# A change to a kernel

A Trainium2 kernel in Tile for eight cores. Each change is traced through the code before it is run; then its result is given, and at the end why.

## The inputs

From the reference program:

~~~python
kernel_name = 'mk_conv_seq_d1_conv_nchw256_86b073'
~~~

The reference program's inputs, by name, type and shape, before any split over the cores:

~~~text
x: bfloat16 [32, 256, 56, 56]
L0_conv_w1: bfloat16 [128, 128, 3, 3]
L0_conv_w2: bfloat16 [128, 128, 3, 3]
L0_conv_bn1_gamma: bfloat16 [128]
L0_conv_bn1_beta: bfloat16 [128]
L0_conv_bn1_mean: bfloat16 [128]
L0_conv_bn1_var: bfloat16 [128]
L0_conv_bn2_gamma: bfloat16 [128]
L0_conv_bn2_beta: bfloat16 [128]
L0_conv_bn2_mean: bfloat16 [128]
L0_conv_bn2_var: bfloat16 [128]
L0_conv_move0_bias: bfloat16 [128]
L0_conv_move1_bias: bfloat16 [128]
~~~

## The kernel

This version passes the check below.

~~~python
from concourse import mybir, bass
from concourse.libnrt import PhysicalAddress, logical_to_physical_core_id
from concourse.kernels.custom_comms.operand import get_peer_info
from concourse.masks import make_identity
BF = mybir.dt.bfloat16
F32 = mybir.dt.float32
OP = mybir.AluOpType
ACTF = mybir.ActivationFunctionType
EPS = 1e-5
NI = 4
HW = 56 * 56
CH = HW // 2
NCHUNK = 7 + 3 * NI
SLOTS = 4
ROWS = 7
G = 56 // ROWS
N = ROWS * 56
def input_shard_spec():
    return {}
def addr(arm, lg):
    return PhysicalAddress.from_phys(
        logical_to_physical_core_id(lg, arm.node_id_4), node_id=arm.node_id_4
    )
def kernel(tc, ins, outs):
    nc = tc.nc
    out = outs[0]
    x = ins["x"]
    ov = out.rearrange("(s k) (j f) h w -> k f j s (h w)", k=NI, f=4)
    pid = nc.sync.partition_id()
    root = pid == 0
    with (
        tc.sbuf_pool(name="const", bufs=1) as cst,
        tc.sbuf_pool(name="data", bufs=1) as dat,
        tc.sbuf_pool(name="work", bufs=3) as wk,
        tc.sbuf_pool(name="landp", bufs=SLOTS) as lp,
        tc.psum_pool(name="ps", bufs=5) as pp,
        tc.psum_pool(name="pss", bufs=1) as pss,
    ):
        A = [dat.tile([128, HW], BF, name=f"a{k}") for k in range(NI)]
        X2 = [[dat.tile([128, CH], BF, name=f"x2{k}{h}") for h in range(2)] for k in range(NI)]
        PU = [[dat.tile([128, CH], BF, name=f"pu{k}{h}") for h in range(2)] for k in range(NI // 2)]
        BA = [dat.tile([128, 58, 58], BF, name=f"ba{k}") for k in range(2)]
        BX = [dat.tile([128, 58, 58], BF, name=f"bx{k}") for k in range(2)]
        FA = dat.tile([128, HW], BF, name="fa")
        FX = dat.tile([128, CH], BF, name="fx")
        ident = cst.tile([128, 128], BF, name="ident")
        make_identity(nc, ident[:])
        prm = cst.tile([8, 128], BF, name="prm")
        prb = cst.tile([2, 128], BF, name="prb")
        pub = cst.tile([128, 2], BF, name="pub")
        w1r = cst.tile([128, 1152], BF, name="w1r")
        w2r = cst.tile([128, 1152], BF, name="w2r")
        xf = x.rearrange("b c h w -> b c (h w)")
        worker, feeder = pid != 0, pid == 1
        apid = nc.scalar.partition_id()
        aworker = apid != 0
        gfeeder = nc.gpsimd.partition_id() == 1
        def own(k, lo, hi, p=pid):
            return xf[bass.ds(p * NI + k, 1), lo:hi, :].rearrange("o c f -> (o c) f")
        def half(h):
            return slice(CH * h, CH * h + CH)
        def load_pu(i, h, b, q=nc.sync, p=pid, **kw):
            q.dma_start(
                out=PU[i][h][64 * b : 64 * b + 64, :], in_=own(2 * i + b, 192, 256, p)[:, half(h)], **kw
            )
        def load_x2(k, q=nc.sync, p=pid, **kw):
            for h in range(2):
                q.dma_start(out=X2[k][h][64:128, :], in_=own(k, 128, 192, p)[:, half(h)], **kw)
        def vec(n):
            return ins["L0_conv_" + n].rearrange("(o c) -> o c", o=1)
        bu0 = ins["L0_conv_move0_bias"].rearrange("(c o) -> c o", o=1)[64:128]
        bo1 = ins["L0_conv_move1_bias"].rearrange("(c t) -> c t", t=2)[:, 1:2]
        w2v = ins["L0_conv_w2"].rearrange("(j t) i h w -> t j (i h w)", t=2)
        def bias_pu(i, h):
            p = PU[i][h][:]
            nc.vector.tensor_scalar(p, p, pubf[:, 0:1], pubf[:, 1:2], OP.add, OP.add)
        def bias_x2(k, h):
            p = X2[k][h][64:128, :]
            nc.vector.tensor_scalar(p, p, b0x, None, OP.add)
        def border(t):
            nc.vector.memset(t[:, 0:1, :], 0.0)
            nc.vector.memset(t[:, 57:58, :], 0.0)
            nc.vector.memset(t[:, 1:57, 0:1], 0.0)
            nc.vector.memset(t[:, 1:57, 57:58], 0.0)
        pubf = cst.tile([128, 2], F32, name="pubf")
        def signs1():
            wb = cst.tile([128, 9, 128], BF, name="wb")
            i = w1r[:].rearrange("p (c k) -> p k c", k=9)
            nc.vector.tensor_scalar(wb[:], i, 0.0, 0.5, OP.is_ge, OP.subtract)
            return wb
        def signs2(wb, k):
            o = wb[:].rearrange("p k (t j) -> p k t j", t=2)
            i = w2r[:].rearrange("p (j t k) -> p k t j", t=2, k=9)
            nc.vector.tensor_scalar(o[:, k], i[:, k], 0.0, 0.5, OP.is_ge, OP.subtract)
        def turn(wb):
            pt = pss.tile([128, 2, 8, 128], BF, name="pt")
            ptf = pt[:].rearrange("p a b c -> p (a b) c")
            for k in range(9):
                nc.tensor.transpose(ptf[:, k], wb[:, k], ident[:])
            return ptf
        def copy_out(ptf, nm):
            wT = cst.tile([128, 9, 128], BF, name=f"wT{nm}")
            nc.vector.tensor_copy(wT[:, 0:5], ptf[:, 0:5])
            nc.scalar.copy(wT[:, 5:9], ptf[:, 5:9])
            return wT
        def binarize(dst, src, r0, r1):
            nc.vector.tensor_scalar(
                dst[:, 1 + r0 : 1 + r1, 1:57],
                src.rearrange("p (h w) -> p h w", w=56),
                0.0, 0.5, OP.is_ge, OP.subtract,
            )
        def binarize_a(k, h):
            binarize(BA[k % 2], A[k][:, half(h)], 28 * h, 28 * h + 28)
        b0x = b1e = s1 = c1 = s2 = c2 = hi1 = lo1 = w1T = w2T = None
        def conv(wT, src, g):
            ps = pp.tile([128, ROWS, 56], F32, name="ps")
            for k in range(9):
                dy, dx = divmod(k, 3)
                nc.tensor.matmul(
                    ps[:], lhsT=wT[:, k], rhs=src[:, ROWS * g + dy : ROWS * g + dy + ROWS, dx : dx + 56],
                    start=(k == 0), stop=(k == 8),
                )
            return ps
        gp = nc.gpsimd
        SYNC = mybir.DependencyInfo(mybir.DependencyClass.Sync, mybir.DependencyReason.DATA)
        def route(src, dst):
            i = get_peer_info(src, dst)
            return i.peer_pid, i.peer_routing_id, i.peer_dma_mask
        def arms():
            for arm in gp.switch_core_id(n=256):
                r = arm.logical % 8
                yield arm, r, [addr(arm, arm.logical - r + q) for q in range(8)]
        def signal(sem, local, arm, to, release):
            p, rid, mask = route(arm.pa, to)
            gp.remote_sem_update(sem, local, p, rid, mask & -mask, release=release)
        def transfer(dst, src, sem, local, arm, to):
            p, rid, mask = route(arm.pa, to)
            gp.remote_dma(dst, src, sem, local, p, rid, mask)
            return mask.bit_count()
        def top_up(sem, n):
            if n:
                gp.sem_inc(sem, n)
        slots = []
        told, outs_, now, issued, seen = (
            tc.alloc_semaphore(n) for n in ("told", "out", "now", "issued", "seen")
        )
        ends = {told: 0, outs_: 0}
        def credit():
            i = len(slots)
            land = lp.tile([128, 7, CH], BF, name="land")
            cr = tc.alloc_semaphore(f"credit{i}")
            slots.append((land, cr))
            ends[told] += 7
            with tc.tile_critical(name=f"credit{i}", done={(now, 1): [land[:]]}):
                gp.clobber_nop([gp.lower_ap(land[:])])
                gp.sem_inc(now, 1)
                for arm, r, peers in arms():
                    if r == 0:
                        for q in range(1, 8):
                            signal(cr, told, arm, peers[q], [land[:]])
                    else:
                        top_up(told, 7)
        stores = []
        def store(land, parts):
            done = []
            for dst, src in parts:
                d = nc.sync.dma_start(out=dst, in_=src, cond=root)
                if len(stores) >= 2:
                    for e in stores[-2]:
                        tc.add_manual_dep(d.ins, e.ins.name, SYNC)
                done.append(d)
            stores.append(done)
        sent = [0]
        def send(tile, pieces, parts, credits=0):
            i = sent[0]
            sent[0] += 1
            while len(slots) < credits:
                credit()
            if i == len(slots):
                slots.append((lp.tile([128, 7, CH], BF, name="land"), None))
            land, cr = slots[i]
            got = tc.alloc_semaphore(f"got{i}")
            out_ = outs_
            n = len(pieces)
            ends[out_] += 16 * n
            with tc.tile_critical(
                name=f"send{i}", done={(issued, 1): [land[:], tile[:]]}
            ):
                gp.clobber_nop([gp.lower_ap(land[:])])
                gp.keepalive_nop([gp.lower_ap(src) for _, _, src in pieces])
                for arm, r, peers in arms():
                    if r:
                        if cr is not None:
                            gp.wait_ge(cr, 1)
                        m = 0
                        for p0, p1, src in pieces:
                            w = src.shape[-1]
                            m += transfer(land[p0:p1, r - 1, 0:w], src, got, out_, arm, peers[0])
                        top_up(out_, 16 * n - m)
                        top_up(got, 80 * n)
                    else:
                        top_up(out_, 16 * n)
                gp.sem_inc(issued, 1)
            with tc.tile_critical(name=f"arrived{i}", done={(seen, 1): [land[:]]}):
                nc.sync.clobber_nop([nc.sync.lower_ap(land[:])])
                nc.sync.wait_ge(got, 80 * n)
                nc.sync.sem_inc(seen, 1)
            store(land, parts(land))
        fsem = {}
        def fed_parts(k):
            if k == 0:
                return [(PU[1][h][:], FA[:, half(h)]) for h in range(2)] + [(w2r[:], w2r[:])]
            parts = [(A[k][:], FA[:])]
            return parts + [(X2[k][h][64:128, :], FX[64 * h : 64 * h + 64, :]) for h in range(2)]
        def fed_tiles(k):
            if k == 0:
                return [PU[1][0][:], PU[1][1][:], w2r[:]]
            return [A[k][:], X2[k][0][:], X2[k][1][:]]
        def feed(k):
            got, out_, done = (tc.alloc_semaphore(f"f{n}{k}") for n in ("got", "out", "issued"))
            fsem[k] = got, out_
            parts = fed_parts(k)
            with tc.tile_critical(name=f"feed{k}", done={(done, 1): fed_tiles(k) + [FA[:], FX[:]][: 1 + (k > 0)]}):
                gp.clobber_nop([gp.lower_ap(d) for d, _ in parts])
                gp.keepalive_nop([gp.lower_ap(d) for _, d in parts])
                for arm, r, peers in arms():
                    if r == 1:
                        assert 48 == sum(transfer(d, f, got, out_, arm, peers[0]) for d, f in parts)
                    else:
                        top_up(out_, 48)
                    if r:
                        top_up(got, 48)
                gp.sem_inc(done, 1)
        def fed(k):
            met = tc.alloc_semaphore(f"fed{k}")
            with tc.tile_critical(name=f"fed{k}", done={(met, 1): fed_tiles(k)}):
                gp.clobber_nop([gp.lower_ap(d) for d, _ in fed_parts(k)])
                gp.wait_ge(fsem[k][0], 48)
                gp.sem_inc(met, 1)
        def stage(k):
            if k == 0:
                for h in range(2):
                    for b in range(2):
                        nc.sync.dma_start(
                            out=FA[64 * b : 64 * b + 64, half(h)], in_=xf[2 + b, 192:256, half(h)], cond=feeder
                        )
                return
            free = tc.alloc_semaphore(f"free{k}")
            with tc.tile_critical(name=f"free{k}", done={(free, 1): [FA[:], FX[:]]}):
                gp.clobber_nop([gp.lower_ap(t[:]) for t in (FA, FX)])
                gp.wait_ge(fsem[k - 1][1], 48)
                gp.sem_inc(free, 1)
            gp.dma_start(out=FA[:], in_=xf[k, 0:128, :], cond=gfeeder)
            for h in range(2):
                gp.dma_start(
                    out=FX[64 * h : 64 * h + 64, :], in_=xf[k, 128:192, half(h)], cond=gfeeder
                )
        def load(k):
            nc.sync.dma_start(out=A[k][:], in_=own(k, 0, 128), cond=worker)
            load_x2(k, cond=worker)
        def st(dst, src):
            nc.sync.dma_start(out=dst, in_=src, cond=root)
        def send_p(i, h, c0, c1_, credits=0):
            cs = slice(CH * h + c0, CH * h + c1_)
            def parts(land):
                return [
                    (ov[2 * i + b, 3][:, 1:, cs], land[64 * b : 64 * b + 64, :, 0 : c1_ - c0])
                    for b in range(2)
                ]
            send(PU[i][h], [(0, 128, PU[i][h][:, c0:c1_])], parts, credits)
        def own_p(i, h):
            for b in range(2):
                st(ov[2 * i + b, 3][:, 0, half(h)], PU[i][h][64 * b : 64 * b + 64, :])
        def send_q(k, credits):
            def parts(land):
                return [(ov[k, 1][:, 1:, half(h)], land[64 * h : 64 * h + 64]) for h in range(2)]
            a = A[k]
            send(a, [(64 * h, 64 * h + 64, a[64:128, half(h)]) for h in range(2)], parts, credits)
            st(ov[k, 1][:, 0, :], a[64:128, :])
        def send_r(k, h, credits):
            x2 = X2[k][h]
            def parts(land):
                return [(ov[k, 2 * q][:, 1:, half(h)], land[64 * q : 64 * q + 64]) for q in range(2)]
            send(x2, [(0, 128, x2[:])], parts, credits)
            for q in range(2):
                st(ov[k, 2 * q][:, 0, half(h)], x2[64 * q : 64 * q + 64, :])
        def evict(ps, s, c):
            t = wk.tile([128, N], F32, name="t")
            nc.scalar.activation(
                t[:], ps[:].rearrange("p h w -> p (h w)"), ACTF.Identity, bias=c[:], scale=s[:]
            )
            return t
        def conv1(k, hook=None, ready=()):
            a, bx = A[k], BX[k % 2]
            ready = list(ready)
            for g in range(G):
                cs = slice(N * g, N * g + N)
                x2 = X2[k][g // (G // 2)][:, N * (g % (G // 2)) : N * (g % (G // 2)) + N]
                t = evict(ready.pop(0) if ready else conv(w1T, BA[k % 2], g), s1, c1)
                nc.vector.tensor_tensor(a[:, cs], t[:], a[:, cs], OP.add)
                nc.vector.tensor_scalar(x2[0:64], a[0:64, cs], 1.0, -1.0, OP.min, OP.max)
                nc.vector.tensor_scalar(
                    a[64:128, cs], a[64:128, cs], hi1[64:128], lo1[64:128], OP.min, OP.max
                )
                binarize(bx, x2, ROWS * g, ROWS * g + ROWS)
                if hook:
                    hook(g)
        def conv2(k, credits, hook=None):
            bx = BX[k % 2]
            for g in range(G):
                x2 = X2[k][g // (G // 2)][:, N * (g % (G // 2)) : N * (g % (G // 2)) + N]
                t = evict(conv(w2T, bx, g), s2, c2)
                nc.vector.tensor_tensor(x2, t[:], x2, OP.add)
                nc.vector.tensor_scalar(x2, x2, 1.0, -1.0, OP.min, OP.max)
                if g == G // 2 - 1:
                    send_r(k, 0, credits[0])
                if hook:
                    hook(g)
            send_r(k, 1, credits[1])
        with tc.manual_schedule():
            nc.scalar.dma_start(
                out=w1r[:], in_=ins["L0_conv_w1"].rearrange("o i h w -> o (i h w)")
            )
            load_pu(0, 0, 0)
            load_pu(0, 0, 1, nc.scalar, apid)
            for h in range(2):
                nc.gpsimd.dma_start(out=pub[64 * h : 64 * h + 64, 0:1], in_=bu0)
                nc.gpsimd.dma_start(out=pub[64 * h : 64 * h + 64, 1:2], in_=bo1)
            for h in range(2):
                nc.sync.dma_start(out=A[0][:, half(h)], in_=own(0, 0, 128)[:, half(h)])
            for i, n in enumerate(["move0_bias", "move1_bias"]):
                nc.scalar.dma_start(out=prb[i : i + 1, :], in_=vec(n))
            def load_bn(m, base):
                for i, n in enumerate(["gamma", "beta", "mean", "var"]):
                    nc.gpsimd.dma_start(out=prm[base + i : base + i + 1, :], in_=vec(f"bn{m}_{n}"))
            load_bn(1, 0)
            load_pu(0, 1, 0)
            load_pu(0, 1, 1, nc.scalar, apid)
            border(BA[0])
            nc.vector.tensor_copy(pubf[:], pub[:])
            bias_pu(0, 0)
            wb1 = signs1()
            binarize_a(0, 0)
            w1T = copy_out(turn(wb1), "1")
            binarize_a(0, 1)
            load_x2(0, nc.scalar, apid)
            for t in range(2):
                nc.scalar.dma_start(out=w2r[64 * t : 64 * t + 64, :], in_=w2v[t], cond=aworker)
            own_p(0, 0)
            send_p(0, 0, 0, 392)
            for b in range(2):
                load_pu(1, 0, b, cond=worker)
            send_p(0, 0, 392, 784)
            load_bn(2, 4)
            bias_pu(0, 1)
            for b in range(2):
                load_pu(1, 1, b, cond=worker)
            send_p(0, 0, 784, CH)
            stage(0)
            load(1)
            own_p(0, 1)
            send_p(0, 1, 0, 784)
            load(2)
            feed(0)
            first = [conv(w1T, BA[0], g) for g in range(2)]
            pq = pss.tile([128, 6, 16], F32, name="pq")
            pr2 = prm[:].rearrange("r (j t) -> r t j", t=2)
            prb2 = prb[:].rearrange("r (j t) -> r t j", t=2)
            def columns(q, c0, rows, lo, hi):
                nc.tensor.matmul(
                    pq[0:64, q, c0 : c0 + rows], lhsT=lo, rhs=ident[0:rows, 0:rows], start=True, stop=True
                )
                nc.tensor.matmul(
                    pq[64:128, q, c0 : c0 + rows], lhsT=hi, rhs=ident[0:rows, 0:rows], start=True, stop=True
                )
            bl, bu, be, bo = prb[:, 0:64], prb[:, 64:128], prb2[:, 0], prb2[:, 1]
            for q, h in enumerate((bu, bo, bl, be)):
                columns(q, 0, 2, h, h)
            bv = cst.tile([128, 4, 2], F32, name="bv")
            nc.vector.tensor_copy(bv[:], pq[:, 0:4, 0:2])
            b0x, b1e = bv[64:128, 2, 0:1], bv[64:128, 3, 1:2]
            pq2 = pss.tile([128, 6, 16], F32, name="pq")
            pq = pq2
            columns(4, 0, 8, prm[:, 0:64], prm[:, 64:128])
            columns(5, 0, 8, pr2[:, 0], pr2[:, 1])
            pv = cst.tile([128, 2, 8], F32, name="pv")
            nc.vector.tensor_copy(pv[:], pq[:, 4:6, 0:8])
            sd = cst.tile([128, 2], F32, name="sd")
            for q in range(2):
                nc.vector.tensor_scalar(sd[:, q : q + 1], pv[:, q, 4 * q + 3 : 4 * q + 4], EPS, None, OP.add)
            nc.scalar.activation(sd[:], sd[:], ACTF.Sqrt)
            nc.vector.reciprocal(sd[:], sd[:])
            def bn_vectors(q, nm):
                inv = cst.tile([128, 1], F32, name=f"inv{nm}")
                s = cst.tile([128, 1], F32, name=f"s{nm}")
                c = cst.tile([128, 1], F32, name=f"c{nm}")
                gamma, beta, mean = (pv[:, q, 4 * q + i : 4 * q + i + 1] for i in range(3))
                nc.vector.tensor_tensor(inv[:], gamma, sd[:, q : q + 1], OP.mult)
                nc.vector.tensor_scalar(s[:], inv[:], 4.0, None, OP.mult)
                nc.vector.tensor_tensor(c[:], mean, inv[:], OP.mult)
                nc.vector.tensor_tensor(c[:], beta, c[:], OP.subtract)
                return s, c
            s1, c1 = bn_vectors(0, "1")
            s2, c2 = bn_vectors(1, "2")
            hi1 = cst.tile([128, 1], F32, name="hi1")
            lo1 = cst.tile([128, 1], F32, name="lo1")
            nc.vector.memset(hi1[0:64], 1.0)
            nc.vector.memset(lo1[0:64], -1.0)
            nc.vector.tensor_scalar(hi1[64:128], b1e, 1.0, None, OP.add)
            nc.vector.tensor_scalar(lo1[64:128], b1e, -1.0, None, OP.add)
            nc.vector.tensor_tensor(c1[64:128], c1[64:128], b1e, OP.add)
            border(BX[0])
            for h in range(2):
                bias_x2(0, h)
            send_p(0, 1, 784, CH, 5)
            load(3)
            fed(0)
            bias_pu(1, 0)
            send_p(1, 0, 0, CH, 6)
            own_p(1, 0)
            stage(1)
            wb2 = cst.tile([128, 9, 128], BF, name="wb2")
            turned = []
            def first_hook(g):
                if g == 5:
                    turned.append(copy_out(turn(wb2), "2"))
                if g == 1:
                    bias_pu(1, 1)
                    send_p(1, 1, 0, CH, 7)
                    own_p(1, 1)
                    feed(1)
                if g == 3:
                    border(BA[1])
                    border(BX[1])
                if g < 3:
                    for k in range(3 * g, 3 * g + 3):
                        signs2(wb2, k)
            def prepare(k):
                def hook(g):
                    if g in (2, 4):
                        binarize_a(k, g // 2 - 1)
                    if g in (5, 6):
                        bias_x2(k, g - 5)
                return hook
            conv1(0, first_hook, first)
            w2T = turned[0]
            send_q(0, 9)
            fed(1)
            stage(2)
            def second_hook(g):
                prepare(1)(g)
                if g == 5:
                    feed(2)
            conv2(0, (10, 11), second_hook)
            fed(2)
            stage(3)
            conv1(1, prepare(2))
            send_q(1, 12)
            feed(3)
            conv1(2)
            send_q(2, 13)
            fed(3)
            conv2(1, (14, 15), prepare(3))
            conv1(3)
            send_q(3, 17)
            conv2(2, (18, 19))
            conv2(3, (19, 19))
            fin = tc.alloc_semaphore("fin")
            with tc.tile_critical(name="fin", done={(fin, 1): [FA[:], FX[:]]}):
                gp.keepalive_nop([gp.lower_ap(FA[:]), gp.lower_ap(FX[:])])
                for sem, n in [*ends.items()] + [(fsem[k][1], 48) for k in fsem]:
                    gp.wait_ge(sem, n)
                gp.sem_inc(fin, 1)
~~~

## The check

Each version is built for the chip and then run in the instruction-level simulator with its race detector on. The run must end, and the outputs must be finite and agree with the reference within bounds. A version can fail by a data race, a semaphore race, a deadlock, NaN or inf, wrong values, a read of memory that it has not written, or a refusal by the build. The simulator fills memory that was never written with NaN and refuses most reads of bytes that still belong to an earlier tile. Tile gives a tile its slot at its first write; tiles of one tag take their slots in the order in which the code first writes them, while other ready work may be reordered; a deadlock over slots is found when the kernel is built.

## Change 1, to the kernel above

~~~diff
--- before.py
+++ after.py
@@ -53,8 +53,6 @@
         xf = x.rearrange("b c h w -> b c (h w)")
         worker, feeder = pid != 0, pid == 1
         apid = nc.scalar.partition_id()
-        aworker = apid != 0
-        gfeeder = nc.gpsimd.partition_id() == 1
         def own(k, lo, hi, p=pid):
             return xf[bass.ds(p * NI + k, 1), lo:hi, :].rearrange("o c f -> (o c) f")
         def half(h):
@@ -171,13 +169,11 @@
                 done.append(d)
             stores.append(done)
         sent = [0]
-        def send(tile, pieces, parts, credits=0):
+        def send(tile, pieces, parts):
             i = sent[0]
             sent[0] += 1
-            while len(slots) < credits:
+            while SLOTS <= len(slots) < min(i + 2, NCHUNK):
                 credit()
-            if i == len(slots):
-                slots.append((lp.tile([128, 7, CH], BF, name="land"), None))
             land, cr = slots[i]
             got = tc.alloc_semaphore(f"got{i}")
             out_ = outs_
@@ -207,25 +203,26 @@
                 nc.sync.sem_inc(seen, 1)
             store(land, parts(land))
         fsem = {}
+        def staged(k):
+            if k == 2:
+                return [A[3][:], X2[3][0][64:128, :], X2[3][1][64:128, :]]
+            return [FA[:], FX[0:64, :], FX[64:128, :]]
+        def stage_tiles(k):
+            return [A[3][:], X2[3][0][:], X2[3][1][:]] if k == 2 else [FA[:], FX[:]]
         def fed_parts(k):
-            if k == 0:
-                return [(PU[1][h][:], FA[:, half(h)]) for h in range(2)] + [(w2r[:], w2r[:])]
-            parts = [(A[k][:], FA[:])]
-            return parts + [(X2[k][h][64:128, :], FX[64 * h : 64 * h + 64, :]) for h in range(2)]
+            return [A[k][:], X2[k][0][64:128, :], X2[k][1][64:128, :]]
         def fed_tiles(k):
-            if k == 0:
-                return [PU[1][0][:], PU[1][1][:], w2r[:]]
             return [A[k][:], X2[k][0][:], X2[k][1][:]]
         def feed(k):
             got, out_, done = (tc.alloc_semaphore(f"f{n}{k}") for n in ("got", "out", "issued"))
             fsem[k] = got, out_
-            parts = fed_parts(k)
-            with tc.tile_critical(name=f"feed{k}", done={(done, 1): fed_tiles(k) + [FA[:], FX[:]][: 1 + (k > 0)]}):
-                gp.clobber_nop([gp.lower_ap(d) for d, _ in parts])
-                gp.keepalive_nop([gp.lower_ap(d) for _, d in parts])
+            dst, src = fed_parts(k), staged(k)
+            with tc.tile_critical(name=f"feed{k}", done={(done, 1): fed_tiles(k) + stage_tiles(k)}):
+                gp.clobber_nop([gp.lower_ap(d) for d in dst])
+                gp.keepalive_nop([gp.lower_ap(d) for d in src])
                 for arm, r, peers in arms():
                     if r == 1:
-                        assert 48 == sum(transfer(d, f, got, out_, arm, peers[0]) for d, f in parts)
+                        assert 48 == sum(transfer(d, f, got, out_, arm, peers[0]) for d, f in zip(dst, src))
                     else:
                         top_up(out_, 48)
                     if r:
@@ -234,54 +231,47 @@
         def fed(k):
             met = tc.alloc_semaphore(f"fed{k}")
             with tc.tile_critical(name=f"fed{k}", done={(met, 1): fed_tiles(k)}):
-                gp.clobber_nop([gp.lower_ap(d) for d, _ in fed_parts(k)])
+                gp.clobber_nop([gp.lower_ap(d) for d in fed_parts(k)])
                 gp.wait_ge(fsem[k][0], 48)
                 gp.sem_inc(met, 1)
+        def free(k):
+            left = tc.alloc_semaphore(f"free{k}")
+            with tc.tile_critical(name=f"free{k}", done={(left, 1): stage_tiles(k)}):
+                nc.sync.clobber_nop([nc.sync.lower_ap(t) for t in staged(k)])
+                nc.sync.wait_ge(fsem[k][1], 48)
+                nc.sync.sem_inc(left, 1)
         def stage(k):
-            if k == 0:
-                for h in range(2):
-                    for b in range(2):
-                        nc.sync.dma_start(
-                            out=FA[64 * b : 64 * b + 64, half(h)], in_=xf[2 + b, 192:256, half(h)], cond=feeder
-                        )
-                return
-            free = tc.alloc_semaphore(f"free{k}")
-            with tc.tile_critical(name=f"free{k}", done={(free, 1): [FA[:], FX[:]]}):
-                gp.clobber_nop([gp.lower_ap(t[:]) for t in (FA, FX)])
-                gp.wait_ge(fsem[k - 1][1], 48)
-                gp.sem_inc(free, 1)
-            gp.dma_start(out=FA[:], in_=xf[k, 0:128, :], cond=gfeeder)
-            for h in range(2):
-                gp.dma_start(
-                    out=FX[64 * h : 64 * h + 64, :], in_=xf[k, 128:192, half(h)], cond=gfeeder
-                )
+            a, lo, hi = staged(k)
+            nc.sync.dma_start(out=a, in_=xf[k, 0:128, :], cond=feeder)
+            for h, d in enumerate((lo, hi)):
+                nc.sync.dma_start(out=d, in_=xf[k, 128:192, half(h)], cond=feeder)
         def load(k):
             nc.sync.dma_start(out=A[k][:], in_=own(k, 0, 128), cond=worker)
             load_x2(k, cond=worker)
         def st(dst, src):
             nc.sync.dma_start(out=dst, in_=src, cond=root)
-        def send_p(i, h, c0, c1_, credits=0):
+        def send_p(i, h, c0, c1_):
             cs = slice(CH * h + c0, CH * h + c1_)
             def parts(land):
                 return [
                     (ov[2 * i + b, 3][:, 1:, cs], land[64 * b : 64 * b + 64, :, 0 : c1_ - c0])
                     for b in range(2)
                 ]
-            send(PU[i][h], [(0, 128, PU[i][h][:, c0:c1_])], parts, credits)
+            send(PU[i][h], [(0, 128, PU[i][h][:, c0:c1_])], parts)
         def own_p(i, h):
             for b in range(2):
                 st(ov[2 * i + b, 3][:, 0, half(h)], PU[i][h][64 * b : 64 * b + 64, :])
-        def send_q(k, credits):
+        def send_q(k):
             def parts(land):
                 return [(ov[k, 1][:, 1:, half(h)], land[64 * h : 64 * h + 64]) for h in range(2)]
             a = A[k]
-            send(a, [(64 * h, 64 * h + 64, a[64:128, half(h)]) for h in range(2)], parts, credits)
+            send(a, [(64 * h, 64 * h + 64, a[64:128, half(h)]) for h in range(2)], parts)
             st(ov[k, 1][:, 0, :], a[64:128, :])
-        def send_r(k, h, credits):
+        def send_r(k, h):
             x2 = X2[k][h]
             def parts(land):
                 return [(ov[k, 2 * q][:, 1:, half(h)], land[64 * q : 64 * q + 64]) for q in range(2)]
-            send(x2, [(0, 128, x2[:])], parts, credits)
+            send(x2, [(0, 128, x2[:])], parts)
             for q in range(2):
                 st(ov[k, 2 * q][:, 0, half(h)], x2[64 * q : 64 * q + 64, :])
         def evict(ps, s, c):
@@ -305,7 +295,7 @@
                 binarize(bx, x2, ROWS * g, ROWS * g + ROWS)
                 if hook:
                     hook(g)
-        def conv2(k, credits, hook=None):
+        def conv2(k, hook=None):
             bx = BX[k % 2]
             for g in range(G):
                 x2 = X2[k][g // (G // 2)][:, N * (g % (G // 2)) : N * (g % (G // 2)) + N]
@@ -313,11 +303,17 @@
                 nc.vector.tensor_tensor(x2, t[:], x2, OP.add)
                 nc.vector.tensor_scalar(x2, x2, 1.0, -1.0, OP.min, OP.max)
                 if g == G // 2 - 1:
-                    send_r(k, 0, credits[0])
+                    send_r(k, 0)
                 if hook:
                     hook(g)
-            send_r(k, 1, credits[1])
+            send_r(k, 1)
         with tc.manual_schedule():
+            for _ in range(SLOTS):
+                slots.append((lp.tile([128, 7, CH], BF, name="land"), None))
+            lands = [land[:] for land, _ in slots]
+            with tc.tile_critical(name="open", done={(now, 1): lands}):
+                gp.clobber_nop([gp.lower_ap(t) for t in lands])
+                gp.sem_inc(now, 1)
             nc.scalar.dma_start(
                 out=w1r[:], in_=ins["L0_conv_w1"].rearrange("o i h w -> o (i h w)")
             )
@@ -335,6 +331,9 @@
                     nc.gpsimd.dma_start(out=prm[base + i : base + i + 1, :], in_=vec(f"bn{m}_{n}"))
             load_bn(1, 0)
             load_pu(0, 1, 0)
+            for h in range(2):
+                for b in range(2):
+                    load_pu(1, h, b)
             load_pu(0, 1, 1, nc.scalar, apid)
             border(BA[0])
             nc.vector.tensor_copy(pubf[:], pub[:])
@@ -345,23 +344,17 @@
             binarize_a(0, 1)
             load_x2(0, nc.scalar, apid)
             for t in range(2):
-                nc.scalar.dma_start(out=w2r[64 * t : 64 * t + 64, :], in_=w2v[t], cond=aworker)
+                nc.scalar.dma_start(out=w2r[64 * t : 64 * t + 64, :], in_=w2v[t])
             own_p(0, 0)
             send_p(0, 0, 0, 392)
-            for b in range(2):
-                load_pu(1, 0, b, cond=worker)
             send_p(0, 0, 392, 784)
             load_bn(2, 4)
             bias_pu(0, 1)
-            for b in range(2):
-                load_pu(1, 1, b, cond=worker)
+            stage(1)
+            load(1)
             send_p(0, 0, 784, CH)
-            stage(0)
-            load(1)
             own_p(0, 1)
             send_p(0, 1, 0, 784)
-            load(2)
-            feed(0)
             first = [conv(w1T, BA[0], g) for g in range(2)]
             pq = pss.tile([128, 6, 16], F32, name="pq")
             pr2 = prm[:].rearrange("r (j t) -> r t j", t=2)
@@ -412,13 +405,13 @@
             border(BX[0])
             for h in range(2):
                 bias_x2(0, h)
-            send_p(0, 1, 784, CH, 5)
-            load(3)
-            fed(0)
+            feed(1)
+            send_p(0, 1, 784, CH)
+            load(2)
             bias_pu(1, 0)
-            send_p(1, 0, 0, CH, 6)
+            send_p(1, 0, 0, CH)
             own_p(1, 0)
-            stage(1)
+            stage(2)
             wb2 = cst.tile([128, 9, 128], BF, name="wb2")
             turned = []
             def first_hook(g):
@@ -426,9 +419,11 @@
                     turned.append(copy_out(turn(wb2), "2"))
                 if g == 1:
                     bias_pu(1, 1)
-                    send_p(1, 1, 0, CH, 7)
+                    send_p(1, 1, 0, CH)
                     own_p(1, 1)
-                    feed(1)
+                    fed(1)
+                    free(1)
+                    stage(3)
                 if g == 3:
                     border(BA[1])
                     border(BX[1])
@@ -444,27 +439,26 @@
                 return hook
             conv1(0, first_hook, first)
             w2T = turned[0]
-            send_q(0, 9)
-            fed(1)
-            stage(2)
+            send_q(0)
+            feed(2)
             def second_hook(g):
                 prepare(1)(g)
-                if g == 5:
-                    feed(2)
-            conv2(0, (10, 11), second_hook)
-            fed(2)
-            stage(3)
+                if g == 6:
+                    fed(2)
+            conv2(0, second_hook)
+            free(2)
+            load(3)
             conv1(1, prepare(2))
-            send_q(1, 12)
+            send_q(1)
             feed(3)
             conv1(2)
-            send_q(2, 13)
+            send_q(2)
             fed(3)
-            conv2(1, (14, 15), prepare(3))
+            conv2(1, prepare(3))
             conv1(3)
-            send_q(3, 17)
-            conv2(2, (18, 19))
-            conv2(3, (19, 19))
+            send_q(3)
+            conv2(2)
+            conv2(3)
             fin = tc.alloc_semaphore("fin")
             with tc.tile_critical(name="fin", done={(fin, 1): [FA[:], FX[:]]}):
                 gp.keepalive_nop([gp.lower_ap(FA[:]), gp.lower_ap(FX[:])])
~~~

### Trace

1. The hunks in order.
 - `aworker` and `gfeeder` go.
 - `send` loses `credits`. Its loop becomes `while SLOTS <= len(slots) < min(i + 2, NCHUNK)`, and the uncredited append goes.
 - `staged`/`stage_tiles` are new: FA/FX for k=1,3 and A[3], X2[3][h][64:128] for k=2. `fed_parts` now lists destinations only.
 - `feed` zips destinations with sources. `fed` clobbers the same destinations. `free(k)` is new and waits on the sync queue; `stage` moves from the gpsimd queue to the sync queue.
 - `send_p/q/r` and `conv2` lose `credits`.
 - An `open` critical allocates four `land` tiles.
 - PU[1] and w2r load on all cores, and feed 0 goes. The calls to stage, feed, fed, free and load are reordered.

2. Names. `aworker` was used only in the w2r load, which is now unconditional. `gfeeder` was used only in the old `stage`. `apid` remains for the scalar loads. All callers of `send_*` and `conv2` use the new signatures. The function `free` is called only with 1 and 2, giving semaphores `free1` and `free2`. No name dangles.

3. Slot counting. Sends in code order: p gives 0 to 6, q0 is 7, r0 is 8 and 9, q1 is 10, q2 is 11, r1 is 12 and 13, q3 is 14, r2 is 15 and 16, r3 is 17 and 18. That is 19, matching NCHUNK = 7 + 12.
 - At i=0,1,2 the bound is 2,3,4 and len is 4, so no credit is made.
 - At i=3 the bound is 5: credit 4. At i=10 it is 12, len is 11: credit 11. At i=17 it is 19, len is 18: credit 18. At i=18 the min holds 19, so none.
 `slots[i]` always exists. Credits number 15, so `ends[told]` is 105 at `fin`; each core gets 7 per credit, the root by seven `signal` calls and the others by `top_up`. The sum agrees.

4. Can credit i+1 before send i deadlock over `bufs=4`? The tile of credit 4 reuses the slot of land 0. Its last accessor is store 0, written inside send 0, before send 3. In general credit i+1 needs store i-3, already issued in code order. On the root, the gpsimd `clobber_nop` waits for that store, which sits on the sync queue behind `arrived{i-3}`, which waits for workers' send i-3. That send needs credit i-3, made at root send i-4. The chain goes strictly backwards in i, to sends 0 to 3 that need no credit. On workers `arrived` is met by `top_up(got, 80 * n)`. First writes of the `land` tag come in order: four in `open`, then credits 4 to 18. No cycle.

5. Could a worker write a land slot that the root still reads? For i>=4 the worker does `gp.wait_ge(cr, 1)`, and `cr` is signalled after the root's clobber of that tile, with `release=[land[:]]`. For i<4 the slot has no earlier tile, and `open` runs only a nop and an increment, writing no bytes. Ordered.

6. Feed 1. `stage(1)` fills FA and FX on core 1 through the sync queue. FX[0:64] and FX[64:128] take the two halves of rows 128:192. `feed(1)` keeps those sources and moves them to the root's A[1], X2[1][0][64:128] and X2[1][1][64:128]. The shapes match: [128,3136] and twice [64,1568]. Three transfers still meet the assert of 48, as the earlier three on that same route did. The root's own `load(1)` has `cond=worker`, so no local DMA writes A[1] there. `fed(1)` comes at g==1 of conv1(0), ahead of `binarize_a(1, ...)` and `bias_x2(1, h)` in conv2(0). The reads follow the full count, which the Trainium skill's page on DMA: Bandwidth & Descriptors makes the point where data has landed.

7. Does reuse of FA for k=3 overtake feed 1's reads? `free(1)` clobbers FA and FX and does `nc.sync.wait_ge(fsem[k][1], 48)`. Its `done` covers `[FA[:], FX[:]]`, so the DMAs of `stage(3)` follow it. On core 1 the 48 comes from three transfers whose whole sum is awaited; elsewhere from `top_up(out_, 48)`. The sync queue of the root waits there for gpsimd's `feed(1)`, placed before send 4, while `free(1)` lies behind arrived 6. No waiting circle arises.

8. A[3] as staging, the unusual part. On core 1 `stage(2)` writes A[3] and X2[3][h][64:128]; `feed(2)` sends them to the root's A[2] and X2[2]; `free(2)` awaits 48 local completions; only then does `load(3)` overwrite them with core 1's own image 3. `load(3)` has moved after `free(2)`, and its former place now holds `load(2)`. Does anything read A[3] as image 3 earlier? The first reader is `prepare(3)` in conv2(1), after `fed(3)`. Does the root's A[3] hold stale data when feed 3 arrives? There both `stage` (cond feeder) and `load` (cond worker) are skipped, so no local DMA meets the remote write. X2[3][h][0:64] is not read as a source; conv1(3) writes those rows before conv2(3) reads them.

9. Cross-core waits for feeds 2 and 3. The root's `fed(2)` lies between sends 8 and 9. Core 1's `feed(2)` follows its send 7, needing credit 7, given before root send 6. The root's `fed(3)` follows send 11; core 1's `feed(3)` follows send 10, needing credit 10, given before root send 9. `feed(3)` reads FA, staged on sync after arrived 6. Every required event is earlier on both cores.

10. Order within compute. `prepare(2)` runs in conv1(1), after `fed(2)`. BA[0] for image 2 is written while conv1(0) is finished. conv1(2) uses BX[0] after conv2(0); conv1(3) uses BX[1] after conv2(1). These pairs are traced through the same tiles and keep their former order.

11. First reads of the unconditional loads. On the root PU[1] now comes from `load_pu(1, h, b)` with pid 0, images 2 and 3, rows 192:256, the same data feed 0 carried. w2r comes from the scalar queue before `signs2`. Both are written before `bias_pu(1, h)` and `signs2`. `load_bn(2, 4)` still precedes `columns(4, ...)`.

12. End. `fin` waits for told, out and the out semaphores of feeds 1, 2 and 3. Feeds 1 and 2 are also awaited on sync, but nothing clears or decrements them, so two waiters are harmless. Semaphores do not grow: feed 0's four and the old `free3` go. No SBUF or PSUM tile is added; four `land` slots remain. The new sync DMAs are plain bf16 copies without a cast, legal on that queue.

13. Weighing. No fault stands. The riskiest new access is core 1's overwrite of A[3] by `load(3)` while `feed(2)` may still read it, and it is closed by `nc.sync.wait_ge(fsem[k][1], 48)` with `done` over the full stage tiles. Next is the earlier credit, closed by the chain of step 4. The forecast is a pass, with residual doubt in how the detector treats remote writes and conditional DMAs.

Verdict before the run: it passes the check (chance of passing: 80 in 100).

### Result

The version passed the check.

## Why change 1 passed

A near version failed with a data race:

~~~text
concourse.bass_interp.WorkerRaceCondition: Worker process crashed during simulation: 1 (exit code 1)
Worker 1 raised bass_rust.RaceCondition: Multi-core race on land_204: prior op issued by core 1, current op issued by core 1 (detected on core 0)
WRITE(land_204) without proper synchronization with prior op WRITE(land_201) that updates got0 to 16, but this WRITE only waited on got0 >= 0.
[cut]
~~~

From that version to this one:

~~~diff
--- before.py
+++ after.py
@@ -173,8 +173,6 @@
             i = sent[0]
             sent[0] += 1
-            while i and len(slots) < min(i + 2, NCHUNK):
+            while SLOTS <= len(slots) < min(i + 2, NCHUNK):
                 credit()
-            while i == 0 and len(slots) < SLOTS:
-                slots.append((lp.tile([128, 7, CH], BF, name="land"), None))
             land, cr = slots[i]
             got = tc.alloc_semaphore(f"got{i}")
@@ -311,4 +309,10 @@
             send_r(k, 1)
         with tc.manual_schedule():
+            for _ in range(SLOTS):
+                slots.append((lp.tile([128, 7, CH], BF, name="land"), None))
+            lands = [land[:] for land, _ in slots]
+            with tc.tile_critical(name="open", done={(now, 1): lands}):
+                gp.clobber_nop([gp.lower_ap(t) for t in lands])
+                gp.sem_inc(now, 1)
             nc.scalar.dma_start(
                 out=w1r[:], in_=ins["L0_conv_w1"].rearrange("o i h w -> o (i h w)")
~~~

The easiest place to break is the slot that each `land` tile gets. Sends 0 to 3 carry `None` as credit, so a worker pushes into the root's slot without `gp.wait_ge(cr, 1)`. That is sound only if those four tiles take the four fresh slots. Credit 4 is made inside send 3, before send 3's own `gp.clobber_nop([gp.lower_ap(land[:])])`.

In this version the critical `open` clobbers all four `lands` first. They take the slots, and credit 4 reuses the slot of land 0 with a credit semaphore.

The near version allocated the four tiles at `i == 0` but had no `open`. Tiles get slots at first write, so the order was lands 0, 1, 2, then credit 4's tile, then land 3. Land 3 fell on land 0's slot, uncredited. The message names this pair: `land_204` against `land_201`, whose write updates `got0`, while the later write had waited only for `got0 >= 0`. The numbering 201 to 204 as sends 0 to 3 is likely; `got0` confirms the first.

The rule is the check's statement that a tile gets its slot at its first write. The kernel before had the same `None` slots, but its first credit came at `send_p(0, 1, 784, CH, 5)`, send 4, after land 3's first write.

The trace in hindsight. The forecast was right. Step 4 decided it with "four in `open`, then credits 4 to 18", and step 5 with "for i<4 the slot has no earlier tile". The closing step ranked the overwrite of A[3] as riskiest and did not point at `open` as the line that the pass hangs on; the near run shows it was. The counts check on recount: 19 sends, 15 credits, 105 for `told`, three transfers to 48. The result settles, for the simulator, the doubt over remote writes and conditional DMAs; a run on a chip is not run.

To carry over. Where a change makes credits one send earlier, list the first writes of the pool tag in code order, and check that every tile sent without a credit is first written before any credited tile takes a slot.
